# A change to a kernel

A Trainium2 kernel in raw Bass. Each change is traced through the code before it is run; then its result is given, and at the end why.

## The inputs

The reference program's inputs, by name, type and shape:

~~~text
x: float32 [4096, 128]
adj: float32 [4096, 4096]
L0_gnn_h0: float32 [4096, 128]
L0_gnn_a: float32 [256, 1]
L0_gnn_temp: float32 [5]
L1_gnn_weight: float32 [128, 128]
L1_gnn_bias: float32 [128]
L2_gnn_gcn_w: float32 [128, 128]
L2_gnn_gcn_b: float32 [128]
L2_gnn_ln_g: float32 [128]
L2_gnn_ln_b: float32 [128]
L2_gnn_w_in: float32 [128, 512]
L2_gnn_conv_w: float32 [256, 4]
L2_gnn_conv_b: float32 [256]
L2_gnn_w_xp: float32 [256, 40]
L2_gnn_w_dt: float32 [8, 256]
L2_gnn_b_dt: float32 [256]
L2_gnn_A_log: float32 [256, 16]
L2_gnn_D_skip: float32 [256]
L2_gnn_w_out: float32 [256, 128]
L3_gnn_W: float32 [128, 128]
L3_gnn_B: float32 [128]
~~~

## The kernel

This version passes the check below. Parts that the changes do not touch are left out, as marked.

~~~python
from contextlib import ExitStack
import concourse.bass as bass
from concourse import mybir
ALU = mybir.AluOpType
ACT = mybir.ActivationFunctionType
AX_X = mybir.AxisListType.X
F32, BF16, F16 = mybir.dt.float32, mybir.dt.bfloat16, mybir.dt.float16
F8, U8, I32 = mybir.dt.float8e4, mybir.dt.uint8, mybir.dt.int32
RMAX = bass.bass_isa.ReduceOp.max
P = 128
N = 4096
D = 128
NT = N // P
BANK = 512
COLS = D + 3
ALPHA = 0.2
THRESH = 1e-6
EPS = 1e-5
SUMSCALE = 16384.0
HALFMAX = 30000.0
ROWNORM = 11.32
SPREAD = 14.0
DI = 256
NH = DI // P
DS = 16
DTR = 8
KC = 4
T = 1024
NCH = N // T
TB = T // BANK
TPC = T // P
class Chain:
    def __init__(self, eng, sem):
        self.eng, self.sem, self.start, self.per = eng, sem, 0, None
    def begin(self, idx=0, per=None):
        self.idx, self.k = idx, 0
        self.per = self.per if per is None else per
    def __call__(self, ins):
        self.k += 1
        ins.then_inc(self.sem, 1)
        at = self.start + self.k
        if self.per is not None:
            at = at + self.idx * self.per
        self.eng.wait_ge(self.sem, at)
    def end(self):
        if self.per is None:
            self.per = self.k
        assert self.per == self.k
    def close(self, n=1):
        self.start += n * self.per
        self.per = None
def build(nc, A, out):
    ctx = ExitStack()
    with ctx:
        ctx.enter_context(nc.allow_non_contiguous_dma(reason="a few small vectors go to one element a partition"))
        sb = lambda n, s, d: ctx.enter_context(nc.sbuf_tensor(n, s, d))
        sem = lambda n: ctx.enter_context(nc.semaphore(n))
        xs = sb("xs", [P, NT, D], F32)
        feat = sb("feat", [P, NT, D], F32)
        y1 = sb("y1", [P, NT, 2 * COLS], F16)
        y2 = sb("y2", [P, NT, 2 * COLS], F16)
# ... lines 62 to 66 left out
        s1T = sb("s1T", [P, 2, N], F8)
        s2T = sb("s2T", [P, 2, N], F8)
# ... lines 69 to 74 left out
        coe = sb("coe", [P, 5], F32)
# ... lines 76 to 96 left out
        EE = sb("EE", [P, 2, NT], F32)
# ... lines 98 to 103 left out
        dsc = sb("dsc", [P, NT], F32)
        rden = sb("rden", [P, NT], F32)
        rsum = sb("rsum", [P, NT], F32)
        k2 = sb("k2", [P, NT], F32)
        g1 = sb("g1", [P, NT], F32)
        g2 = sb("g2", [P, NT], F32)
        sc = sb("sc", [P, 48], F32)
        stat = sb("stat", [P, 4], F32)
        red = sb("red", [P, 4], F32)
        ta = sb("ta", [P, 2, 2 * COLS], F32)
        tb = sb("tb", [P, 2 * COLS], F32)
        tc = sb("tc", [P, COLS + 9], F32)
        h0t = sb("h0t", [P, 2, D], F32)
# ... lines 117 to 124 left out
        xn = sb("xn", [P, 2, D], F32)
# ... lines 126 to 129 left out
        PS = ctx.enter_context(nc.psum_tensor("PS", [P, 8, BANK], F32))
        stS = nc.dram_tensor("scratch_s1T", [NT, P, N], U8).ap()
        stM = nc.dram_tensor("scratch_mT", [NT, P, N], U8).ap()
        f2d = nc.dram_tensor("scratch_f2", [1, N], F32).ap()
        bcd = nc.dram_tensor("scratch_bc", [2 * DS, N], F32).ap()
# ... lines 135 to 139 left out
        S = {n: sem(n) for n in (
# ... lines 141 to 150 left out
        def passed(eng):
            eng.sem_inc(S["pad"], 1)
        def rows(ap):
            return ap.rearrange("p a n -> p (a n)").bitcast(F32)[:, 0:4 * T].rearrange("p (k t) -> p k t", t=T)
# ... lines 155 to 163 left out
        BC = adjt[:, :, :].rearrange("p a n -> p (a n)").rearrange("p (s k t) -> p s k t", k=2, t=T)
        NB = 4
# ... lines 166 to 169 left out
        PER = NH * DS
        CR = {"m_h": 2, "m_dBu": NH * NB, "m_hC": NH * NB, "m_st": 4, "m_y": 2, "m_yg": 2 * NH, "m_o": 2, "m_yo": 2, "m_x3": 2,
              "m_bcS": 16, "m_out": 32}
        PE_AHEAD = {4: range(16), 8: [16], 9: [17], 10: [18], 11: [19], 14: [20], 15: [21], 18: [22], 19: [23]}
        ACT_AHEAD = {7: [0, 1], 12: [2, 3], 17: [4], **{20 + k // 2: [5 + k - 1, 5 + k] for k in range(1, 10, 2)}}
        DVE_AHEAD = {27 + k: [k] for k in range(4)}
        SYNC_AHEAD = 12
        EARLY = 4
        assert min(*PE_AHEAD, *ACT_AHEAD, *DVE_AHEAD) >= EARLY
        def halves(ap, a):
            if isinstance(a, int):
                return ap[:, NH * (a % 2):NH * (a % 2) + NH, :]
            return ap[:, bass.ds((a & 1) * NH, NH), :]
        def half(ap, a, h):
            if isinstance(a, int):
                return ap[:, NH * (a % 2) + h, :]
            return ap[:, bass.ds((a & 1) * NH + h, 1), :].rearrange("p o t -> p (o t)")
        def chunks(eng, ahead, parts, steps, tail, c0):
            for k in range(parts):
                ahead(k, c0, 0)
            steps(c0, 0, 0, EARLY, True)
            def chunk(c, a, more):
                steps(c, a, EARLY, PER, more)
                tail(c, a, more, lambda: steps(c + 1, a + 1, 0, EARLY, True) if more else None)
            with eng.Fori(0, NCH - 1) as a:
                chunk(a + c0 if c0 else a, a, True)
            chunk(c0 + NCH - 1, NCH - 1, False)
        def bank2(b):
            return PS[:, b:b + TB, :].rearrange("p b n -> p (b n)")
        def mamba_sync(q, c0):
            def ahead(k, c, a):
                q.wait_ge(S["m_dbcE"], c + 1)
                passed(q)
                q.dma_start(bcd[:, bass.ds(a * T, T)], dbcs[DTR:DTR + 2 * DS, :]).then_inc(S["m_bcS"], 16)
            def steps(c, a, lo, hi, more):
                if lo == 0:
                    q.wait_ge(S["m_bcS"], c * 16 + (CR["m_bcS"] + 16))
                for n in range(NB if lo else 0, DS if lo else NB):
                    q.wait_ge(S["m_dBu"], c * PER + NH * (n + 1))
                    q.wait_ge(S["m_hC"], c * PER + NH * (n + 1))
                    passed(q)
                    q.dma_start(BC[:, n % NB, :, :], bcd.rearrange("(k n) t -> n k t", k=2)[n, :, bass.ds(a * T, T)].partition_broadcast(P)).then_inc(S[f"m_BC{n % NB}"], 16)
                    if more and n == SYNC_AHEAD:
                        ahead(0, c + 1, a + 1)
            def tail(c, a, more, early):
                early()
                if not c0:
                    q.wait_ge(S["m_x3"], c + (CR["m_x3"] + 1))
                    passed(q)
                    q.dma_start(out.rearrange("(t p) d -> p t d", p=P)[:, bass.ds(a * TPC, TPC), :], zo).then_inc(S["m_out"], 16)
            chunks(q, ahead, 1, steps, tail, c0)
# ... lines 221 to 252 left out
            def steps(c, a, lo, hi, more):
                for i in range(lo, hi):
                    if more:
                        for k in PE_AHEAD.get(i, ()):
                            ahead(k, c + 1, a + 1)
                    h = i % NH
                    if i == 0:
                        p.wait_ge(S["m_yg"], c * NH + CR["m_yg"])
                    p.wait_ge(S["m_hC"], c * PER + (CR["m_hC"] + i + 1))
                    for b in range(TB):
                        ins = p.matmul(PS[:, TB * h + b, :], idf[:], hC[:, i % 2, b * BANK:(b + 1) * BANK], start=(i < NH), stop=(i >= PER - NH))
                    ins.then_inc(S["m_y"], 1)
            def tail(c, a, more, early):
                p.wait_ge(S["m_sp"], c * NH + (2 * NH if more else NH))
                p.wait_ge(S["m_yg"], c * NH + (CR["m_yg"] + NH))
                for t in range(TPC):
                    for h in range(NH):
                        ins = p.matmul(PS[:, 6 + t // 4, t % 4 * D:t % 4 * D + D], yg[:, h, t * P:(t + 1) * P], wout[:, h, :], start=(h == 0), stop=(h == NH - 1))
                ins.then_inc(S["m_yo"], 1)
                early()
            chunks(p, ahead, 24, steps, tail, c0)
        def mamba_scalar(s, ch, c0):
            def ahead(k, c, a):
# ... lines 276 to 291 left out
                else:
                    h, j = (k - 5) // 5, (k - 5) % 5
                    v_, w = bank2(4 + TB * h), half(dtu4, a, h)
                    if j == 0:
                        if h == 0:
                            ch.begin(a, 4 * NH)
                            s.wait_ge(S["m_x3"], c + (CR["m_x3"] - 1))
                            if not c0:
                                s.wait_ge(S["m_out"], c * 16 + (CR["m_out"] - 16))
                        s.wait_ge(S["m_dt"], c * NH + h + 1)
                        ch(s.activation(ex[:, h, :], v_, ACT.Abs, bias=bdt[:, h:h + 1]))
# ... lines 303 to 310 left out
                    else:
                        if h == 0:
                            s.wait_ge(S["m_dt"], c * NH + NH)
                            s.wait_ge(S["m_bcS"], c * 16 + (CR["m_bcS"] + 16))
                        passed(s)
                        s.activation(lnw[:, h, :], w, ACT.Ln).then_inc(S["m_sp"], 1)
                        if h == NH - 1:
                            ch.end()
            def steps(c, a, lo, hi, more):
                for i in range(lo, hi):
                    n, h = i // NH, i % NH
                    if i == 0:
                        s.wait_ge(S["m_dtu"], c + 1)
                    s.wait_ge(S["m_h"], c * PER + (i + 1))
                    passed(s)
                    s.activation(dA[:, i % 2, :], half(dt4, a, h), ACT.Exp, scale=Aneg[:, h, n:n + 1]).then_inc(S["m_dA"], 1)
                    if more:
                        for k in ACT_AHEAD.get(i, ()):
                            ahead(k, c + 1, a + 1)
            def tail(c, a, more, early):
                early()
                for r in range(1 if c0 else 2):
                    s.wait_ge(S["m_var"], (c - c0 if c0 else c) * (1 if c0 else 2) + (2 * NCH if c0 else 0) + r + 1)
                    s.activation(rstd8[:], mv8[:, :, 1], ACT.Sqrt, bias=sc[:, 12:13]).then_inc(S["m_std"], 1)
            chunks(s, ahead, 15, steps, tail, c0)
            ch.close(NCH)
        def mamba_gpsimd(g, c0):
            def steps(c, a, lo, hi, more):
                g.wait_ge(S["m_dtu"], c + 1)
                for i in range(lo, hi):
                    n, h = i // NH, i % NH
                    if h == 0:
                        g.wait_ge(S[f"m_BC{n % NB}"], c * (16 * DS // NB) + 16 * (n // NB + 1))
                    g.wait_ge(S["m_h"], c * PER + (i + 1))
                    passed(g)
                    g.tensor_tensor(dBu[:, i % 2, :], half(dtu4, a, h), BC[:, n % NB, 0, :], ALU.mult).then_inc(S["m_dBu"], 1)
            chunks(g, None, 0, steps, lambda c, a, more, early: early(), c0)
        def mamba_vector(v, ct, c0):
# ... lines 349 to 362 left out
            def steps(c, a, lo, hi, more):
                def readout(i):
                    n, h = i // NH, i % NH
                    v.wait_ge(S["m_h"], c * PER + (CR["m_h"] + i + 1))
                    v.tensor_copy(state[:, i:i + 1], hh[:, i % 4, T - 1:T]).then_inc(S["m_st"], 1)
                    if h == 0:
                        v.wait_ge(S[f"m_BC{n % NB}"], c * (16 * DS // NB) + 16 * (n // NB + 1))
                    v.wait_ge(S["m_y"], c * PER + (i + 1))
                    v.tensor_tensor(hC[:, i % 2, :], hh[:, i % 4, :], BC[:, n % NB, 1, :], ALU.mult).then_inc(S["m_hC"], 1)
                for i in range(lo, hi):
                    v.wait_ge(S["m_dA"], c * PER + i + 1)
                    v.wait_ge(S["m_dBu"], c * PER + (CR["m_dBu"] + i + 1))
                    v.wait_ge(S["m_st"], c * PER + (i + 1))
                    v.wait_ge(S["m_hC"], c * PER + (CR["m_hC"] + i - 3))
                    v.tensor_tensor_scan(hh[:, i % 4, :], dA[:, i % 2, :], dBu[:, i % 2, :], state[:, i:i + 1], ALU.mult, ALU.add).then_inc(S["m_h"], 1)
                    if more:
# ... lines 379 to 383 left out
            def tail(c, a, more, early):
                ct.begin(a, 1 + NH + 3 * (1 if c0 else 2))
                v.wait_ge(S["m_y"], c * PER + (CR["m_y"] + PER))
                for h in range(NH):
                    u_ = half(u4, a, h)
# ... lines 389 to 391 left out
                r = xs[:, bass.ds(a * TPC, TPC), :]
                v.wait_ge(S["m_yo"], c + (CR["m_yo"] + 1))
                ct(v.tensor_tensor(zt, PS[:, 6:8, :].rearrange("p b (t d) -> p (b t) d", d=D), r, ALU.add))
                v.sem_inc(S["m_o"], 1)
                for k in range(1 if c0 else 2):
# ... lines 397 to 402 left out
                    ins.then_inc(S["m_var"], 1)
                    v.wait_ge(S["m_std"], (c - c0 if c0 else c) * (1 if c0 else 2) + (2 * NCH if c0 else 0) + k + 1)
                    ct(v.reciprocal(rstd8[:], rstd8[:]))
                    for t in range(TPC):
# ... lines 407 to 417 left out
        GT = s1r[:, :, :].rearrange("p a n -> p (a n)").bitcast(F32)
        KEYS1, KEYS2, CONV, GCN, DIST = range(5)
        ASKS = [2, 2, 1, 1, 3]
        RHS = [xs, feat, feat, feat, feat]
        STEPS = [17, 14, 7, 6, 9]
        NEG = -9000000000000000.0
        def if_general(eng, body):
            eng.wait_ge(S["s_flag"], 1)
            r = eng.value_load(flag[0:1, 0:1])
            with eng.If(r > 0):
                eng.drain().then_inc(S["g_bar"], 1)
                eng.wait_ge(S["g_bar"], 5)
                body(eng)
        def general_sync(q):
            q.dma_start(xs[:, :, :], A["x"].rearrange("(t p) d -> p t d", p=P)).then_inc(S["g_in"], 16)
            q.dma_start(f2row[:, 0:N], f2d[0].partition_broadcast(P)).then_inc(S["g_in"], 16)
            q.dma_start(W3[:], A["L3_gnn_W"]).then_inc(S["g_in"], 16)
            q.dma_start(b3row[:], A["L3_gnn_B"].partition_broadcast(P)).then_inc(S["g_in"], 16)
            for m in range(5):
                if m == DIST:
                    mamba_sync(q, NCH)
                with q.Fori(0, NT) as it:
                    q.wait_ge(S["g_end"], it + (1 + m * NT))
                    passed(q)
                    if m == KEYS2:
                        q.dma_start(h0t[:, 0, :], h0_rows[bass.ds(it, 1)].rearrange("o p d -> (o p) d")).then_inc(S["g_adj"], 16)
                    q.dma_start(A0, adj_rows[bass.ds(it, 1)].rearrange("o p n -> (o p) n")).then_inc(S["g_adj"], 16)
                    if m == DIST:
                        q.wait_ge(S["g_fin"], it + 2)
                        passed(q)
                        q.dma_start(out_rows[bass.ds(it, 1)].rearrange("o p d -> (o p) d"), outt[:, 0, :]).then_inc(S["g_out"], 16)
            q.wait_ge(S["g_out"], 16 * NT)
        def general_pe(p):
            def product(m):
                with p.Fori(0, NT) as it:
                    p.wait_ge(S["g_rows"], it + (1 + m * NT))
                    for g in range(8):
                        if g >= 2:
                            p.wait_ge(S["g_trE"], it * 8 + (8 * m * NT + g - 1))
                        for k in range(4):
                            j = 4 * g + k
                            src = A0 if m in (CONV, GCN) else A1
                            ins = p.transpose(PS[:, 4 + g % 2, k * P:(k + 1) * P], src[:, j * P:(j + 1) * P], idf[:])
# ... lines 461 to 465 left out
                    if m == GCN:
                        p.wait_ge(S["g_hx"], it + 1)
                        p.transpose(PS[:, 6, 0:P], xn[:, 0, :], idf[:]).then_inc(S["g_hT"], 1)
            def project(k, W):
                with p.Fori(0, NT) as t:
                    p.wait_ge(S["g_px"], t + (1 + k * NT))
                    p.transpose(PS[:, 4, 0:P], xn[:, 0, :], idf[:]).then_inc(S["g_pT"], 1)
                    p.wait_ge(S["g_pE"], t + (1 + k * NT))
                    p.matmul(PS[:, 5, 0:D], xTt[:, 0, :], W[:], start=True, stop=True).then_inc(S["g_py"], 1)
# ... lines 475 to 484 left out
        def general_scalar(s, ch):
# ... lines 486 to 488 left out
                    def asked():
                        asks[0] += 1
                        s.wait_ge(S["g_ask"], it * ASKS[m] + asks[0])
# ... lines 492 to 511 left out
            def project(k):
                with s.Fori(0, NT) as t:
                    s.wait_ge(S["g_pT"], t + (1 + k * NT))
                    s.activation(xTt[:, 0, :], PS[:, 4, 0:P], ACT.Copy).then_inc(S["g_pE"], 1)
            product(KEYS1)
            product(KEYS2)
            s.wait_ge(S["g_fin"], 1)
            s.activation(dsc[:], dinv[:], ACT.Sqrt).then_inc(S["g_std"], 1)
            project(0)
            product(CONV)
# ... lines 522 to 526 left out
        def general_gpsimd(g):
            mamba_gpsimd(g, NCH)
        def general_vector(v, ct, norm):
            row = lambda ap, t: ap[:, bass.ds(t, 1), :].rearrange("p o d -> p (o d)")
            z = tb[:, 0:D]
# ... lines 532 to 537 left out
                    def ask(ins):
                        asks[0] += 1
                        ins.then_inc(S["g_ask"], 1)
                        v.wait_ge(S["g_did"], it * ASKS[m] + (base + asks[0]))
# ... lines 542 to 654 left out
        block = ctx.enter_context(nc.Block())
        def tiles(eng, step, n=NT, lag=0):
            head = 4 if lag else 2
            for it in range(head):
                step(it, it % 2, it)
            with eng.Fori(head // 2, n // 2) as i:
                step(i * 2, 0, None)
                step(i * 2 + 1, 1, None)
            for it in range(n, n + lag):
                step(it, it % 2, it)
        @block.sync
        def _(q):
            q.dma_start(xs[:, :, :], A["x"].rearrange("(t p) d -> p t d", p=P)).then_inc(S["s_x"], 16)
            q.dma_start(acol[:], A["L0_gnn_a"].rearrange("(k d) o -> d (k o)", k=2)).then_inc(S["s_x"], 16)
            q.dma_start(adjt[:, 0, :], adj_rows[0]).then_inc(S["adj0"], 16)
# ... lines 670 to 692 left out
            def step(it, par, static):
                q.wait_ge(S["a_s1E"], 4 * (it + 1))
                passed(q)
                q.dma_start(stS[bass.ds(it, 1)].rearrange("o p n -> (o p) n"), s1T[:, par, :].bitcast(U8)).then_inc(S[f"a_stS{par}"], 16)
                q.dma_start(stM[bass.ds(it, 1)].rearrange("o p n -> (o p) n"), mT[:, par, :].bitcast(U8)).then_inc(S[f"a_stM{par}"], 16)
                if static is None or static < NT - 2:
                    q.wait_ge(S["a_s1"], it + 1)
                    passed(q)
                    q.dma_start(adjt[:, par, :], adj_rows[bass.ds(it + 2, 1)].rearrange("o p n -> (o p) n")).then_inc(S[f"adj{par}"], 16)
# ... lines 702 to 711 left out
            def step(it, par, static):
                if static == 0:
                    q.wait_ge(S["a_prod"], NT)
                    q.wait_ge(S["a_s2"], NT)
                elif static == 1:
                    pass
                else:
                    q.wait_ge(S["b_prod"], it - 1)
                passed(q)
                q.dma_start(s1T[:, par, :].bitcast(U8), stS[bass.ds(it, 1)].rearrange("o p n -> (o p) n")).then_inc(S[f"b_ldS{par}"], 16)
                q.dma_start(mT[:, par, :].bitcast(U8), stM[bass.ds(it, 1)].rearrange("o p n -> (o p) n")).then_inc(S[f"b_ldM{par}"], 16)
                if static is None or static >= 2:
                    q.wait_ge(S["b_x1"], it - 1)
                passed(q)
                q.dma_start(h0t[:, par, :], h0_rows[bass.ds(it, 1)].rearrange("o p d -> (o p) d")).then_inc(S[f"b_h{par}"], 16)
            tiles(q, step)
            for st, prev in (("c", "b"), ("d", "c")):
                def step(it, par, static):
                    if static == 0:
                        q.wait_ge(S[prev + "_prod"], NT)
                    elif static != 1:
                        q.wait_ge(S[st + "_prod"], it - 1)
                    passed(q)
                    q.dma_start(mT[:, par, :].bitcast(U8), stM[bass.ds(it, 1)].rearrange("o p n -> (o p) n")).then_inc(S[f"{st}_ldM{par}"], 16)
                tiles(q, step)
            mamba_sync(q, 0)
            q.wait_ge(S["m_out"], CR["m_out"] + 16 * NCH)
            q.wait_ge(S["s_f2d"], 16)
            if_general(q, general_sync)
        @block.tensor
        def _(p):
            p.wait_ge(S["s_id"], 4)
            p.wait_ge(S["s_x"], 32)
            for t in range(NT):
                g = t // 4
                if t % 4 == 0 and g >= 2:
                    p.wait_ge(S["s_xT"], g - 1)
                ins = p.transpose(PS[:, g % 2, (t % 4) * P:(t % 4 + 1) * P], xs[:, t, :], idf[:])
                if t % 4 == 3:
                    ins.then_inc(S["s_tr0"], 1)
            p.wait_ge(S["s_xT"], NT // 4)
            p.wait_ge(S["s_col"], 1)
            for b in range(8):
                ins = p.matmul(PS[:, b, :], a2rep[:], xT[:, b * BANK:(b + 1) * BANK], start=True, stop=True)
                ins.then_inc(S["s_f"], 1)
            p.wait_ge(S["s_fc"], 8)
            for t in range(NT):
                ins = p.matmul(PS[:, 0, 2 * t:2 * t + 2], xT[:, t * P:(t + 1) * P], acol[:], start=True, stop=True)
            ins.then_inc(S["s_f"], 1)
            p.wait_ge(S["p_w"], 1)
            p.matmul(PS[:, 1, 0:2 * D], ones[:], tb[:, 0:2 * D], start=True, stop=True).then_inc(S["s_f"], 1)
            p.wait_ge(S["s_y0"], 1)
            def step(it, par, static):
                if static is None or static < NT:
                    p.wait_ge(S[f"adj{par}"], 16 * (it // 2 + 1) if static is not None else 16 * (it - par) // 2 + 16)
                    for g in range(8):
                        if static != 0 or g >= 2:
                            p.wait_ge(S["a_adjE"], 8 * it + g - 1)
                        for k in range(4):
                            j = 4 * g + k
                            ins = p.transpose(PS[:, 4 + g % 2, k * P:(k + 1) * P], adjt[:, par, j * P:(j + 1) * P], idf[:])
                        ins.then_inc(S["a_adjT"], 1)
                    p.wait_ge(S["a_s1"], it + 1)
                    for g in range(4):
                        if static != 0 or g >= 2:
                            p.wait_ge(S["a_s1E"], 4 * it + g - 1)
                        bank = PS[:, 6 + g % 2, :].bitcast(BF16)
                        for k in range(8):
                            j = 8 * g + k
                            ins = p.transpose(bank[:, k * P:(k + 1) * P], s1r[:, par, j * P:(j + 1) * P], idb[:])
                        ins.then_inc(S["a_s1Tp"], 1)
                if static is None or static >= 1:
                    op = 1 - par
                    p.wait_ge(S["a_s1E"], 4 * it)
                    if static is None or static >= 3:
                        p.wait_ge(S["a_tail"], it - 2)
                    passed(p)
                    for j in range(NT):
                        p.matmul(PS[:, 2 * op, 0:2 * COLS], s1T[:, op, j * P:(j + 1) * P], y1[:, j, :], start=(j == 0), stop=(j == NT - 1))
                    p.wait_ge(S["a_s2"], it)
                    passed(p)
                    for j in range(NT):
                        ins = p.matmul(PS[:, 2 * op + 1, 0:2 * COLS], s2T[:, op, j * P:(j + 1) * P], y2[:, j, :], start=(j == 0), stop=(j == NT - 1))
                    ins.then_inc(S["a_prod"], 1)
            tiles(p, step, lag=1)
            def step(it, par, static):
                if static == 0:
                    p.wait_ge(S["a_spl"], NT)
                    p.wait_ge(S["a_low"], NT)
                if static is None or static < NT:
                    p.wait_ge(S[f"b_ldS{par}"], (it - par) * 8 + 16)
                    if static is None or static >= 2:
                        p.wait_ge(S["b_tail"], it - 1)
                    passed(p)
                    for j in range(NT):
                        p.matmul(PS[:, 2 * par, 0:2 * D], s1T[:, par, j * P:(j + 1) * P], y1b[:, j, :], start=(j == 0), stop=(j == NT - 1))
                    p.wait_ge(S["b_s2"], it + 1)
                    passed(p)
                    for j in range(NT):
                        ins = p.matmul(PS[:, 2 * par + 1, 0:2 * D], s2T[:, par, j * P:(j + 1) * P], y2b[:, j, :], start=(j == 0), stop=(j == NT - 1))
                    ins.then_inc(S["b_prod"], 1)
                if static is None or static >= 2:
                    project("b", W1, it - 2, par)
            def project(st, W, t, par):
                p.wait_ge(S[st + "_x1" if st == "b" else st + "_x"], t + 1)
                if st == "d" and t is not None:
                    p.wait_ge(S["d_xTe"], t)
                p.transpose(PS[:, 4, 0:P], xn[:, par, :], idf[:]).then_inc(S[st + "_xTp"], 1)
                if W is not None:
                    p.wait_ge(S[st + "_xTe"], t + 1)
                    p.wait_ge(S[st + "_low"], t)
                    p.matmul(PS[:, 5, 0:D], xTt[:, par, :], W[:], start=True, stop=True).then_inc(S[st + "_y"], 1)
            tiles(p, step, lag=2)
            for st, W, y, prev in (("c", Wg, y1, "b"), ("d", None, y2, "c")):
                def step(it, par, static):
                    if static == 0:
                        p.wait_ge(S[prev + "_hi"], NT)
                        p.wait_ge(S[prev + "_low"], NT)
                    if static is None or static < NT:
                        p.wait_ge(S[f"{st}_ldM{par}"], (it - par) * 8 + 16)
                        if static is None or static >= 2:
                            p.wait_ge(S[st + "_x"], it - 1)
                        passed(p)
                        for j in range(NT):
                            ins = p.matmul(PS[:, par, 0:2 * D], mT[:, par, j * P:(j + 1) * P], y[:, j, 0:2 * D], start=(j == 0), stop=(j == NT - 1))
                        ins.then_inc(S[st + "_prod"], 1)
                    if static is None or static >= 2:
                        project(st, W, it - 2, par)
# ... lines 840 to 844 left out
        def _(g):
# ... lines 846 to 852 left out
            def step(it, par, static):
                g.wait_ge(S["a_s1E"], 4 * it + 4)
                if static is None or static >= 2:
                    g.wait_ge(S["a_prod"], it - 1)
                passed(g)
                g.tensor_tensor(s2T[:, par, :], mT[:, par, :], s1T[:, par, :], ALU.subtract, saturate=False).then_inc(S["a_s2"], 1)
            tiles(g, step)
            g.wait_ge(S["s_red"], 3)
            g.partition_all_reduce(stat[:], red[:], P, RMAX).then_inc(S["s_red"], 1)
            for st, x in (("b", "b_x1"), ("c", "c_x")):
                def step(it, par, static):
                    g.wait_ge(S[x], it + 1)
                    g.tensor_copy(xs[:, bass.ds(it, 1), :].rearrange("p o d -> p (o d)"), xn[:, par, :]).then_inc(S[st + "_cp"], 1)
                tiles(g, step)
            mamba_gpsimd(g, 0)
            if_general(g, general_gpsimd)
        @block.scalar
        def _(s):
# ... lines 871 to 895 left out
            def step(it, par, static):
                if static is None or static < NT:
                    for g in range(8):
                        s.wait_ge(S["a_adjT"], 8 * it + g + 1)
                        if g == 0 and (static is None or static >= 2):
                            s.wait_ge(S[f"a_stM{par}"], (it - par) * 8)
                            s.wait_ge(S["a_s2"], it - 1)
                        passed(s)
                        s.activation(mT[:, par, g * BANK:(g + 1) * BANK], PS[:, 4 + g % 2, :], ACT.Copy, saturate=False).then_inc(S["a_adjE"], 1)
                    for g in range(4):
                        s.wait_ge(S["a_s1Tp"], 4 * it + g + 1)
                        if g == 0 and (static is None or static >= 2):
                            s.wait_ge(S[f"a_stS{par}"], (it - par) * 8)
                            s.wait_ge(S["a_prod"], it - 1)
                        passed(s)
                        s.activation(s1T[:, par, g * 1024:(g + 1) * 1024], PS[:, 6 + g % 2, :].bitcast(BF16), ACT.Copy, saturate=False).then_inc(S["a_s1E"], 1)
                if static is None or static >= 2:
                    t = it - 2
                    s.wait_ge(S["a_prod"], it - 1)
                    if static is None or static >= 4:
                        s.wait_ge(S["a_tail"], it - 3)
                    s.activation(ta[:, par, :], PS[:, 2 * par, 0:2 * COLS], ACT.Copy, scale=Ea[:, bass.ds(t, 1)]).then_inc(S["a_ta"], 1)
                    s.wait_ge(S["a_feat"], it - 1)
                    f = feat[:, bass.ds(t, 1), :].rearrange("p o d -> p (o d)")
                    s.activation(y1b[:, bass.ds(t, 1), 0:D].rearrange("p o d -> p (o d)"), f, ACT.Copy, scale=Es2[:, 0, bass.ds(t, 1)])
                    s.activation(y2b[:, bass.ds(t, 1), 0:D].rearrange("p o d -> p (o d)"), f, ACT.Copy, scale=Es2[:, 1, bass.ds(t, 1)]).then_inc(S["a_spl"], 1)
            tiles(s, step, lag=2)
            s.wait_ge(S["s_ex"], 2)
            s.activation(dsc[:], dinv[:], ACT.Sqrt).then_inc(S["s_exd"], 1)
            def rstd_step(st, t, par):
                s.wait_ge(S[st + "_var"], t + 1)
                s.activation(rstd[:, par:par + 1], mv[:, 1:2], ACT.Sqrt, bias=sc[:, 12:13]).then_inc(S[st + "_std"], 1)
            def evac_xT(st, t, par, scale):
                s.wait_ge(S[st + "_xTp"], t + 1)
                s.activation(xTt[:, par, :], PS[:, 4, 0:P], ACT.Copy).then_inc(S[st + "_xTe"], 1)
                s.wait_ge(S[st + "_y"], t + 1)
            def step(it, par, static):
                if static is None or static < NT:
                    s.wait_ge(S["b_prod"], it + 1)
                    if static is None or static >= 2:
                        s.wait_ge(S["b_tail"], it - 1)
                    s.activation(ta[:, par, 0:2 * D], PS[:, 2 * par, 0:2 * D], ACT.Copy, scale=g1[:, bass.ds(it, 1)]).then_inc(S["b_ta"], 1)
                    rstd_step("b", it, par)
                if static is None or static >= 2:
                    t, op = it - 2, par
                    evac_xT("b", t, op, None)
                    s.activation(y1[:, bass.ds(t, 1), 0:D].rearrange("p o d -> p (o d)"), PS[:, 5, 0:D], ACT.Copy, scale=dsc[:, bass.ds(t, 1)]).then_inc(S["b_hi"], 1)
            tiles(s, step, lag=2)
            def step(it, par, static):
                if static is None or static < NT:
                    s.wait_ge(S["c_prod"], it + 1)
                    if static is None or static >= 2:
                        s.wait_ge(S["c_x"], it - 1)
                    s.activation(ta[:, par, 0:D], PS[:, par, D:2 * D], ACT.Copy).then_inc(S["c_ta"], 1)
                    rstd_step("c", it, par)
                if static is None or static >= 2:
                    t, op = it - 2, par
                    evac_xT("c", t, op, None)
                    s.activation(y2[:, bass.ds(t, 1), 0:D].rearrange("p o d -> p (o d)"), PS[:, 5, 0:D], ACT.Copy, scale=sc[:, 11:12]).then_inc(S["c_hi"], 1)
            tiles(s, step, lag=2)
            def step(it, par, static):
                if static is None or static < NT:
                    s.wait_ge(S["d_prod"], it + 1)
                    if static is None or static >= 2:
                        s.wait_ge(S["d_x"], it - 1)
                    s.activation(ta[:, par, 0:D], PS[:, par, D:2 * D], ACT.Copy, scale=sc[:, 13:14]).then_inc(S["d_ta"], 1)
                    rstd_step("d", it, par)
                if static is None or static >= 2:
                    t = it - 2
                    s.wait_ge(S["d_xTp"], t + 1)
                    s.activation(h2T[:, bass.ds(t * P + 3, P)], PS[:, 4, 0:P], ACT.Identity, scale=lng[:, 0:1], bias=lnb[:, 0:1]).then_inc(S["d_xTe"], 1)
# ... lines 967 to 970 left out
        def _(v):
# ... lines 972 to 1030 left out
            ct = Chain(v, S["g_chain"])
            def row(ap, t):
                return ap[:, bass.ds(t, 1), :].rearrange("p o d -> p (o d)")
            def step(it, par, static):
                if static is None or static < NT:
                    ch.begin(it)
                    v.wait_ge(S[f"adj{par}"], (it - par) * 8 + 16)
                    if static is None or static >= 2:
                        v.wait_ge(S["a_s1Tp"], 4 * (it - 1))
                    ch(v.scalar_tensor_tensor(out=s1r[:, par, :], in0=adjt[:, par, :], scalar=0.0, in1=adjt[:, par, :],
                                              op0=ALU.is_gt, op1=ALU.not_equal, accum_out=cnt[:, bass.ds(it, 1)]))
                    v.scalar_tensor_tensor(out=s1r[:, par, :], in0=f2row[:, 0:N], scalar=nf1[:, bass.ds(it, 1)], in1=adjt[:, par, :],
                                           op0=ALU.is_gt, op1=ALU.mult).then_inc(S["a_s1"], 1)
                    ch.end()
                if static is None or static >= 2:
                    t = it - 2
                    one = lambda ap: ap[:, bass.ds(t, 1)]
                    ct.begin(t)
                    Bq = PS[:, 2 * par + 1, 0:2 * COLS]
                    v.wait_ge(S["a_ta"], it - 1)
                    taq = ta[:, par, :]
                    sq = slice(D + 1, D + 2 + COLS, COLS)
                    ct(v.scalar_tensor_tensor(out=tb[:], in0=Bq, scalar=one(Eb), in1=taq, op0=ALU.mult, op1=ALU.add))
                    ct(v.tensor_scalar(tc[:, 0:2], taq[:, sq], one(Ea), None, ALU.mult))
                    ct(v.scalar_tensor_tensor(out=tc[:, 2:4], in0=Bq[:, sq], scalar=one(Eb2), in1=tc[:, 0:2], op0=ALU.mult, op1=ALU.add))
                    ct(v.tensor_copy(tc[:, 6:7], Bq[:, D + 2:D + 3]))
                    ct(v.tensor_tensor(one(deg), PS[:, 2 * par, D + 2:D + 3], tc[:, 6:7], ALU.add))
                    ct(v.tensor_tensor(tc[:, 4:5], tc[:, 2:3], tc[:, 3:4], ALU.add))
                    v.sem_inc(S["a_tail"], 1)
                    ct(v.tensor_tensor(tc[:, 8:8 + D + 1], tb[:, 0:D + 1], tb[:, COLS:COLS + D + 1], ALU.add))
                    ct(v.reciprocal(one(rden), tc[:, 8 + D:9 + D]))
                    ct(v.tensor_scalar(tc[:, 5:6], tc[:, 4:5], one(rden), 0.5 * SUMSCALE, ALU.mult, ALU.mult))
                    ct(v.tensor_scalar(one(rsum), tc[:, 5:6], one(rden), None, ALU.mult))
                    ct(v.tensor_tensor(tc[:, 4:5], sc[:, 22:23], one(rsum), ALU.subtract))
                    ct(v.tensor_tensor(tc[:, 5:6], sc[:, 4:5], one(rden), ALU.mult))
                    ct(v.tensor_scalar(tb[:, 0:D], row(xs, t), tc[:, 4:5], None, ALU.mult))
                    ct(v.scalar_tensor_tensor(out=tb[:, 0:D], in0=tc[:, 8:8 + D], scalar=tc[:, 5:6], in1=tb[:, 0:D], op0=ALU.mult, op1=ALU.add))
                    ct(v.tensor_scalar(tb[:, D:2 * D], tb[:, 0:D], -THRESH, THRESH, ALU.max, ALU.min))
                    v.tensor_tensor(row(feat, t), tb[:, 0:D], tb[:, D:2 * D], ALU.subtract).then_inc(S["a_feat"], 1)
                    v.wait_ge(S["a_spl"], it - 1)
                    for k, y in ((0, y1b), (1, y2b)):
                        ct(v.scalar_tensor_tensor(out=y[:, bass.ds(t, 1), D:2 * D].rearrange("p o d -> p (o d)"), in0=row(feat, t), scalar=Es2[:, k, bass.ds(t, 1)],
                                                  in1=y[:, bass.ds(t, 1), 0:D].rearrange("p o d -> p (o d)"), op0=ALU.mult, op1=ALU.subtract))
                    v.sem_inc(S["a_low"], 1)
                    ct.end()
# ... lines 1076 to 1085 left out
            v.tensor_scalar(flag[:], stat[:, 0:1], 0.5, None, ALU.is_gt).then_inc(S["s_flag"], 1)
            ct(v.tensor_scalar(g1[:], rden[:], sc[:, 5:6], None, ALU.mult))
            ct(v.tensor_tensor(g2[:], g1[:], Eb[:], ALU.mult))
            ct(v.tensor_tensor(g1[:], g1[:], Ea[:], ALU.mult))
            ct(v.tensor_scalar(k2[:], rsum[:], coe[:, 1:2], sc[:, 25:26], ALU.mult, ALU.add))
            ct(v.tensor_scalar(dinv[:], deg[:], 1.0, None, ALU.add))
            v.sem_inc(S["s_ex"], 1)
            v.wait_ge(S["s_exd"], 2)
            ct(v.reciprocal(dinv[:], dsc[:]))
            ct(v.tensor_scalar(dsc[:], dinv[:], sc[:, 10:11], None, ALU.mult))
            ct(v.tensor_scalar(deg[:], dinv[:], sc[:, 8:9], None, ALU.mult))
            v.sem_inc(S["s_ex"], 1)
            ct.end(); ct.close()
            def norm(st, z, dst, par, inc):
                ct(v.bn_stats(bn6[:], z))
                passed(v)
                v.bn_aggr(mv[:], bn6[:]).then_inc(S[st + "_var"], 1)
                v.wait_ge(S[st + "_std"], inc)
                ct(v.reciprocal(rstd[:, par:par + 1], rstd[:, par:par + 1]))
                return v.tensor_scalar(dst, z, mv[:, 0:1], rstd[:, par:par + 1], ALU.subtract, ALU.mult)
            def stepB(it, par, static):
                one = lambda ap: ap[:, bass.ds(it, 1)]
                if static is None or static < NT:
                    masks(it, par, static)
                    ct.begin(it)
                    v.wait_ge(S["b_ta"], it + 1)
                    ct(v.scalar_tensor_tensor(out=tb[:, 0:2 * D], in0=PS[:, 2 * par + 1, 0:2 * D], scalar=one(g2), in1=ta[:, par, 0:2 * D], op0=ALU.mult, op1=ALU.add))
                    v.sem_inc(S["b_tail"], 1)
                    ct(v.tensor_tensor(tb[:, 0:D], tb[:, 0:D], tb[:, D:2 * D], ALU.add))
                    ct(v.scalar_tensor_tensor(out=tb[:, D:2 * D], in0=tb[:, 0:D], scalar=sc[:, 27:28], in1=row(feat, it), op0=ALU.mult, op1=ALU.add))
                    ct(v.scalar_tensor_tensor(out=tb[:, 0:D], in0=tb[:, 0:D], scalar=coe[:, 1:2], in1=row(xs, it), op0=ALU.mult, op1=ALU.add))
                    ct(v.scalar_tensor_tensor(out=tb[:, 0:D], in0=tb[:, D:2 * D], scalar=one(k2), in1=tb[:, 0:D], op0=ALU.mult, op1=ALU.add))
                    v.wait_ge(S[f"b_h{par}"], (it - par) * 8 + 16)
                    ct(v.scalar_tensor_tensor(out=tb[:, 0:D], in0=h0t[:, par, :], scalar=sc[:, 26:27], in1=tb[:, 0:D], op0=ALU.mult, op1=ALU.add))
                    if static is None or static >= 2:
                        v.wait_ge(S["b_xTp"], it - 1)
                        v.wait_ge(S["b_cp"], it - 1)
                    norm("b", tb[:, 0:D], xn[:, par, :], par, it + 1).then_inc(S["b_x1"], 1)
                    v.wait_ge(S["b_x1"], it + 1)
                    ct.end()
                if static is None or static >= 2:
                    lowpart("b", y1, feat, dsc, it - 2)
            def masks(it, par, static):
                v.wait_ge(S[f"b_ldS{par}"], (it - par) * 8 + 16)
                v.wait_ge(S[f"b_ldM{par}"], (it - par) * 8 + 16)
                if static is None or static >= 2:
                    v.wait_ge(S["b_prod"], it - 1)
                passed(v)
                v.tensor_tensor(s2T[:, par, :], mT[:, par, :], s1T[:, par, :], ALU.subtract, saturate=False).then_inc(S["b_s2"], 1)
            def lowpart(st, y, keep, scale, t):
                v.wait_ge(S[st + "_hi"], t + 1)
                sca = scale[:, bass.ds(t, 1)] if keep is not None else scale
                hi = y[:, bass.ds(t, 1), 0:D].rearrange("p o d -> p (o d)")
                low = y[:, bass.ds(t, 1), D:2 * D].rearrange("p o d -> p (o d)")
                if keep is not None:
                    v.tensor_scalar(row(keep, t), PS[:, 5, 0:D], sca, None, ALU.mult)
                v.scalar_tensor_tensor(out=low, in0=PS[:, 5, 0:D], scalar=sca, in1=hi, op0=ALU.mult, op1=ALU.subtract).then_inc(S[st + "_low"], 1)
            tiles(v, stepB, lag=2)
            ct.close(NT)
            def stepC(it, par, static):
                if static is None or static < NT:
                    ct.begin(it)
                    if static == 0:
                        v.wait_ge(S["b_cp"], NT)
                    v.wait_ge(S["c_ta"], it + 1)
                    ct(v.tensor_tensor(tb[:, 0:D], ta[:, par, 0:D], row(feat, it), ALU.add))
                    ct(v.tensor_tensor(tb[:, 0:D], PS[:, par, 0:D], tb[:, 0:D], ALU.add))
                    ct(v.scalar_tensor_tensor(out=tb[:, 0:D], in0=tb[:, 0:D], scalar=deg[:, bass.ds(it, 1)], in1=row(xs, it), op0=ALU.mult, op1=ALU.add))
                    ct(v.tensor_tensor(tb[:, 0:D], tb[:, 0:D], b1row[:], ALU.add))
                    if static is None or static >= 2:
                        v.wait_ge(S["c_xTp"], it - 1)
                        v.wait_ge(S["c_cp"], it - 1)
                    norm("c", tb[:, 0:D], xn[:, par, :], par, it + 1).then_inc(S["c_x"], 1)
                    v.wait_ge(S["c_x"], it + 1)
                    ct.end()
                if static is None or static >= 2:
                    lowpart("c", y2, None, sc[:, 11:12], it - 2)
            tiles(v, stepC, lag=2)
            ct.close(NT)
            def stepD(it, par, static):
                ct.begin(it)
                v.wait_ge(S["d_ta"], it + 1)
                ct(v.scalar_tensor_tensor(out=tb[:, 0:D], in0=PS[:, par, 0:D], scalar=sc[:, 13:14], in1=ta[:, par, 0:D], op0=ALU.mult, op1=ALU.add))
                ct(v.tensor_tensor(tb[:, 0:D], tb[:, 0:D], bgrow[:], ALU.add))
                ct(v.tensor_scalar(tb[:, 0:D], tb[:, 0:D], 0.0, None, ALU.max))
                if static is None or static >= 2:
                    v.wait_ge(S["d_xTp"], it - 1)
                norm("d", tb[:, 0:D], xn[:, par, :], par, it + 1).then_inc(S["d_x"], 1)
                v.wait_ge(S["d_x"], it + 1)
                ct.end()
# ... lines 1176 to 1185 left out
_INS = ['x', 'adj', 'L0_gnn_h0', 'L0_gnn_a', 'L0_gnn_temp', 'L1_gnn_weight', 'L1_gnn_bias', 'L2_gnn_gcn_w', 'L2_gnn_gcn_b', 'L2_gnn_ln_g', 'L2_gnn_ln_b', 'L2_gnn_w_in', 'L2_gnn_conv_w', 'L2_gnn_conv_b', 'L2_gnn_w_xp', 'L2_gnn_w_dt', 'L2_gnn_b_dt', 'L2_gnn_A_log', 'L2_gnn_D_skip', 'L2_gnn_w_out', 'L3_gnn_W', 'L3_gnn_B']
_OUTS = [((4096, 128), 'float32')]
def kernel(**inputs):
# ... lines 1189 to 1194 left out
    for name in _INS:
        a = _np.ascontiguousarray(inputs[name])
        arrays[f"in_{name}_dram"] = a
        args[name] = nc.dram_tensor(f"in_{name}_dram", a.shape, _mybir.dt.from_np(a.dtype), kind="ExternalInput").ap()
    shape, dtype = _OUTS[0]
    out = nc.dram_tensor("out_0_dram", shape, _mybir.dt.from_np(_np.dtype(dtype)), kind="ExternalOutput").ap()
# ... lines 1201 to 1204 left out
~~~

## The check

Each version is built for the chip and then run in the instruction-level simulator with its race detector on. The run must end, and the outputs must be finite and agree with the reference within bounds. A version can fail by a data race, a semaphore race, a deadlock, NaN or inf, wrong values, a read of memory that it has not written, or a refusal by the build. The simulator fills memory that was never written with NaN and refuses most reads of bytes that still belong to an earlier tile.

## Change 1, to the kernel above

~~~diff
--- before.py
+++ after.py
@@ -436,6 +436,8 @@
             for m in range(5):
                 if m == DIST:
                     mamba_sync(q, NCH)
+                    q.wait_ge(S["m_dBu"], CR["m_dBu"] + 2 * NCH * PER)
+                    q.wait_ge(S["m_hC"], CR["m_hC"] + 2 * NCH * PER)
                 with q.Fori(0, NT) as it:
                     q.wait_ge(S["g_end"], it + (1 + m * NT))
                     passed(q)
@@ -762,17 +764,30 @@
             p.matmul(PS[:, 1, 0:2 * D], ones[:], tb[:, 0:2 * D], start=True, stop=True).then_inc(S["s_f"], 1)
             p.wait_ge(S["s_y0"], 1)
             def step(it, par, static):
-                if static is None or static < NT:
+                new, old = static is None or static < NT, static is None or static >= 1
+                op = 1 - par
+                if new:
                     p.wait_ge(S[f"adj{par}"], 16 * (it // 2 + 1) if static is not None else 16 * (it - par) // 2 + 16)
-                    for g in range(8):
+                for g in range(8):
+                    if new:
                         if static != 0 or g >= 2:
                             p.wait_ge(S["a_adjE"], 8 * it + g - 1)
                         for k in range(4):
                             j = 4 * g + k
                             ins = p.transpose(PS[:, 4 + g % 2, k * P:(k + 1) * P], adjt[:, par, j * P:(j + 1) * P], idf[:])
                         ins.then_inc(S["a_adjT"], 1)
+                    if old:
+                        if g == 0:
+                            p.wait_ge(S["a_s1E"], 4 * it)
+                            if static is None or static >= 3:
+                                p.wait_ge(S["a_tail"], it - 2)
+                            passed(p)
+                        for j in range(4 * g, 4 * g + 4):
+                            p.matmul(PS[:, 2 * op, 0:2 * COLS], s1T[:, op, j * P:(j + 1) * P], y1[:, j, :], start=(j == 0), stop=(j == NT - 1))
+                if new:
                     p.wait_ge(S["a_s1"], it + 1)
-                    for g in range(4):
+                for g in range(4):
+                    if new:
                         if static != 0 or g >= 2:
                             p.wait_ge(S["a_s1E"], 4 * it + g - 1)
                         bank = PS[:, 6 + g % 2, :].bitcast(BF16)
@@ -780,18 +795,13 @@
                             j = 8 * g + k
                             ins = p.transpose(bank[:, k * P:(k + 1) * P], s1r[:, par, j * P:(j + 1) * P], idb[:])
                         ins.then_inc(S["a_s1Tp"], 1)
-                if static is None or static >= 1:
-                    op = 1 - par
-                    p.wait_ge(S["a_s1E"], 4 * it)
-                    if static is None or static >= 3:
-                        p.wait_ge(S["a_tail"], it - 2)
-                    passed(p)
-                    for j in range(NT):
-                        p.matmul(PS[:, 2 * op, 0:2 * COLS], s1T[:, op, j * P:(j + 1) * P], y1[:, j, :], start=(j == 0), stop=(j == NT - 1))
-                    p.wait_ge(S["a_s2"], it)
-                    passed(p)
-                    for j in range(NT):
-                        ins = p.matmul(PS[:, 2 * op + 1, 0:2 * COLS], s2T[:, op, j * P:(j + 1) * P], y2[:, j, :], start=(j == 0), stop=(j == NT - 1))
+                    if old:
+                        if g == 0:
+                            p.wait_ge(S["a_s2"], it)
+                            passed(p)
+                        for j in range(8 * g, 8 * g + 8):
+                            ins = p.matmul(PS[:, 2 * op + 1, 0:2 * COLS], s2T[:, op, j * P:(j + 1) * P], y2[:, j, :], start=(j == 0), stop=(j == NT - 1))
+                if old:
                     ins.then_inc(S["a_prod"], 1)
             tiles(p, step, lag=1)
             def step(it, par, static):
@@ -1104,27 +1114,30 @@
                 ct(v.reciprocal(rstd[:, par:par + 1], rstd[:, par:par + 1]))
                 return v.tensor_scalar(dst, z, mv[:, 0:1], rstd[:, par:par + 1], ALU.subtract, ALU.mult)
             def stepB(it, par, static):
-                one = lambda ap: ap[:, bass.ds(it, 1)]
                 if static is None or static < NT:
                     masks(it, par, static)
-                    ct.begin(it)
-                    v.wait_ge(S["b_ta"], it + 1)
-                    ct(v.scalar_tensor_tensor(out=tb[:, 0:2 * D], in0=PS[:, 2 * par + 1, 0:2 * D], scalar=one(g2), in1=ta[:, par, 0:2 * D], op0=ALU.mult, op1=ALU.add))
-                    v.sem_inc(S["b_tail"], 1)
-                    ct(v.tensor_tensor(tb[:, 0:D], tb[:, 0:D], tb[:, D:2 * D], ALU.add))
-                    ct(v.scalar_tensor_tensor(out=tb[:, D:2 * D], in0=tb[:, 0:D], scalar=sc[:, 27:28], in1=row(feat, it), op0=ALU.mult, op1=ALU.add))
-                    ct(v.scalar_tensor_tensor(out=tb[:, 0:D], in0=tb[:, 0:D], scalar=coe[:, 1:2], in1=row(xs, it), op0=ALU.mult, op1=ALU.add))
-                    ct(v.scalar_tensor_tensor(out=tb[:, 0:D], in0=tb[:, D:2 * D], scalar=one(k2), in1=tb[:, 0:D], op0=ALU.mult, op1=ALU.add))
-                    v.wait_ge(S[f"b_h{par}"], (it - par) * 8 + 16)
-                    ct(v.scalar_tensor_tensor(out=tb[:, 0:D], in0=h0t[:, par, :], scalar=sc[:, 26:27], in1=tb[:, 0:D], op0=ALU.mult, op1=ALU.add))
-                    if static is None or static >= 2:
-                        v.wait_ge(S["b_xTp"], it - 1)
-                        v.wait_ge(S["b_cp"], it - 1)
-                    norm("b", tb[:, 0:D], xn[:, par, :], par, it + 1).then_inc(S["b_x1"], 1)
-                    v.wait_ge(S["b_x1"], it + 1)
-                    ct.end()
-                if static is None or static >= 2:
-                    lowpart("b", y1, feat, dsc, it - 2)
+                if static is None or 1 <= static <= NT:
+                    tailB(it - 1, 1 - par, static is None or static >= 3)
+                if static is None or static >= 3:
+                    lowpart("b", y1, feat, dsc, it - 3)
+            def tailB(t, par, ringed):
+                one = lambda ap: ap[:, bass.ds(t, 1)]
+                ct.begin(t)
+                v.wait_ge(S["b_ta"], t + 1)
+                ct(v.scalar_tensor_tensor(out=tb[:, 0:2 * D], in0=PS[:, 2 * par + 1, 0:2 * D], scalar=one(g2), in1=ta[:, par, 0:2 * D], op0=ALU.mult, op1=ALU.add))
+                v.sem_inc(S["b_tail"], 1)
+                ct(v.tensor_tensor(tb[:, 0:D], tb[:, 0:D], tb[:, D:2 * D], ALU.add))
+                ct(v.scalar_tensor_tensor(out=tb[:, D:2 * D], in0=tb[:, 0:D], scalar=sc[:, 27:28], in1=row(feat, t), op0=ALU.mult, op1=ALU.add))
+                ct(v.scalar_tensor_tensor(out=tb[:, 0:D], in0=tb[:, 0:D], scalar=coe[:, 1:2], in1=row(xs, t), op0=ALU.mult, op1=ALU.add))
+                ct(v.scalar_tensor_tensor(out=tb[:, 0:D], in0=tb[:, D:2 * D], scalar=one(k2), in1=tb[:, 0:D], op0=ALU.mult, op1=ALU.add))
+                v.wait_ge(S[f"b_h{par}"], (t - par) * 8 + 16)
+                ct(v.scalar_tensor_tensor(out=tb[:, 0:D], in0=h0t[:, par, :], scalar=sc[:, 26:27], in1=tb[:, 0:D], op0=ALU.mult, op1=ALU.add))
+                if ringed:
+                    v.wait_ge(S["b_xTp"], t - 1)
+                    v.wait_ge(S["b_cp"], t - 1)
+                norm("b", tb[:, 0:D], xn[:, par, :], par, t + 1).then_inc(S["b_x1"], 1)
+                v.wait_ge(S["b_x1"], t + 1)
+                ct.end()
             def masks(it, par, static):
                 v.wait_ge(S[f"b_ldS{par}"], (it - par) * 8 + 16)
                 v.wait_ge(S[f"b_ldM{par}"], (it - par) * 8 + 16)
@@ -1140,7 +1153,7 @@
                 if keep is not None:
                     v.tensor_scalar(row(keep, t), PS[:, 5, 0:D], sca, None, ALU.mult)
                 v.scalar_tensor_tensor(out=low, in0=PS[:, 5, 0:D], scalar=sca, in1=hi, op0=ALU.mult, op1=ALU.subtract).then_inc(S[st + "_low"], 1)
-            tiles(v, stepB, lag=2)
+            tiles(v, stepB, lag=3)
             ct.close(NT)
             def stepC(it, par, static):
                 if static is None or static < NT:
~~~

### Trace

1. Hunks in the diff's order.
 - `general_sync`: two waits on `m_dBu` and `m_hC` after `mamba_sync(q, NCH)`.
 - Stage A PE step: the products of tile it-1 (banks 2*op and 2*op+1, `s1T`, `s2T`, `y1`, `y2`) are interleaved with tile it's transposes (banks 4 to 7). The waits on `a_s1E`, `a_tail` and `a_s2` move with them.
 - `stepB`: `masks(it)` stays, the tail becomes `tailB(it - 1, 1 - par, ...)`, and `lowpart` moves to it-3.
 - The stage B vector loop goes from `lag=2` to `lag=3`.

2. General waits. The values are 8 + 2\*4\*32 = 264 for both semaphores, with `CR` = NH\*NB = 8. Can 264 be reached? GpSimd increments `m_dBu` once per i, 32 a chunk over 8 chunks, which is 256. `CR` is the credit that existing waits such as `c * PER + (CR["m_dBu"] + i + 1)` already assume; at c=7, i=31 that wait asks 224+8+32 = 264. The PE's own `m_hC` wait also asks 264 for its last matmul. Both are therefore exactly the final totals. The queue's remaining work is the DIST loads and the output stores, which do not feed the recurrence in printed code. general_vector is left out.

3. Stage A shape of the loop. `tiles(p, step, lag=1)` runs static 0 to 3, Fori it=4 to 31, then static 32.
 - it=0: `new` only, so no product runs.
 - it=1: op=0, product of tile 0 into banks 0 and 1.
 - it=32: par=0, op=1, `old` only, product of tile 31 into banks 2 and 3; `ins` comes from the last matmul.
 - First loop: j = 4g..4g+3 for g=0..7 covers 0..31. Second loop: 8g..8g+7 for g=0..3 covers 0..31.
 - `start` falls at j=0 and `stop` at j=31 in each. One `a_prod` is raised per step, 32 in all.

4. Do the interleaved transposes disturb the open accumulation? The Trainium skill's PSUM page says a `first_mm` matmul or a transpose clears bits only in its own 2 KiB bank and the quadrants it writes. Transposes use banks 4, 5, 6 and 7; products use 0 to 3. In the first loop only bank 2*op is open, in the second only bank 2*op+1. The sums survive.

5. Bank reuse at a middle trip, it=6, op=1. Product 5 writes banks 2 and 3, last used by tile 3. The PE waits `a_tail` >= 4, so tails 0..3 have passed. The vector raises `a_tail` after waiting `a_ta` and after its chained reads of `Bq`, `Bq[:, sq]` and `PS[:, 2 * par, D + 2:D + 3]`. Both readers are therefore done. For it=1 and 2 there is no tail wait: banks 0 to 3 were last written before `s_f`, and the PE passed `s_fc` and `s_y0`, as in the old order.

6. Operands read earlier. Product it-1 waits `a_s1E` >= 4*it, so all four pieces of `s1T[op]` are written. `s2T[op]` keeps `a_s2` >= it. The scalar engine overwrites `s1T[par]` at step it only after `a_prod` >= it-1, meaning products through it-2; the other half is the one being read. Are `y1` and `y2` ready? Their writers are left out. The first product now passes `s_y0`, `a_s1` >= 1 and `a_s1E` >= 4 instead of `a_s1` >= 2 as well. The extra `a_s1` only marked a second mask from the vector queue, which is FIFO, so no setup write hangs on it in the printed lines.

7. Deadlock in stage A: the PE now stalls at g=0 of step it, before transposes 1..7. `a_s1E` >= 4*it is scalar step it-1, whose transposes all went out in PE step it-1; that scalar step waits `a_prod` >= it-2, products through it-3, finished in PE step it-2. `a_tail` >= it-2 is vector step it-1 with t=it-3: it needs `a_ta` >= it-2 from scalar step it-1, again satisfied. That vector step's masks need `a_s1Tp` >= 4*(it-2), the transposes through it-3. In the second loop, transposes g>=2 need scalar `s1T` pieces of step it, which wait `a_prod` >= it-1, products through it-2, done in PE step it-1. `a_s2` >= it is GpSimd step it-1, needing `a_s1E` >= 4*it and `a_prod` >= it-2. Every edge points to work already issued.

8. Is `adjt[par]` overwritten while being transposed? The sync queue first waits `a_s1E` >= 4*(it+1), which needs the `s1r` transposes issued after every `adjt` transpose of that tile. TensorE matmuls complete in program order, as the skill's TensorE page states, so the reads are over.

9. Stage B indices. lag=3 gives static 0..3, it=4..31, then 32, 33, 34. Masks run for 0..31. Tails run at it=1..32, covering t=0..31. `lowpart` runs at it=3..34, covering t=0..31. Parity: it=32 has par 0, so tail 31 gets 1. At dynamic it=2i, t=2i-1, par 1, the `b_h1` wait is (2i-2)*8+16 = 16i, the count after the load of odd tile 2i-1. `ringed` is false at t=0,1 and true from t=2. `ct.begin(t)` starts at t=0 with `per` None, `end` sets it, and 32 tails match `ct.close(NT)`.

10. Deadlock in stage B at step s. `masks(s)` needs `b_prod` >= s-1, product s-2; that needs `b_tail` >= s-3 and `b_s2` >= s-1, both earlier. `tailB(s-1)` needs `b_ta` >= s: product s-1 needs `b_tail` >= s-2, tails through s-3, done in vector step s-2. PE step s-1 then runs project(s-3), needing `b_x1` >= s-2 (vector step s-2) and `b_low` >= s-3 (lowparts through s-4, at the end of vector step s-1). Scalar step s-1 gives `b_std` >= s after `b_var`, then evacuates s-3 and raises `b_hi` >= s-2, which is just what `lowpart(s-3)` awaits. PE project(s-2) in step s needs `b_low` >= s-2, raised by that lowpart, which needs only PE step s-1. At the end, PE step 33's project(31) awaits `b_low` >= 31, lowparts through 30, at vector step 33; vector step 34 then takes 31. No cycle appears.

11. Stage B memory. Two tiles now overlap: could product t+2 overwrite banks before tail t? It waits `b_tail` >= t+1, and so does `ta`. `h0t[par]` reloads after `b_x1` >= it-1, the tail of it-2. `xn[par]` is guarded by `b_xTp` and `b_cp` >= t-1. `mT`/`s1T` reload after `b_prod` >= it-1, which follows `b_s2`. `feat` row it-3 is overwritten after tail it-3 read it. Bank 5 keeps `b_low` before the next matmul. `masks` uses none of `tb`, `mv` or `rstd`. Stage C's PE start waits `b_low` >= 32, after every tail.

12. Weighing. No fault was found; new operands and dtypes are the old ones. The riskiest new access is the earlier product write into banks 2*op and 2*op+1 during transposes, closed by `p.wait_ge(S["a_tail"], it - 2)`. The remaining doubt is in left-out writers of `y1`/`y2` and the general branch. The forecast is a pass.

Verdict before the run: it passes the check (chance of passing: 90 in 100).

### Result

The version passed the check.

## Why change 1 passed

A near version deadlocked:

~~~text
DeadlockException: Deadlock detected!
simulate(): machine quiescent with 7 timeline(s) still parked — deadlock:
  The program has branches, so an instruction said to be still to come may never run.
  Core 0: DVE is stuck at I-8133 (EventSemaphore, just before kernel.py:1147): b_ldS0 (Sem139) is 256 and must be >= 272. Everything found on this core that adds to it has run; SP I-170 (DMACopy, kernel.py:723) is the last in program order.
[cut]
~~~

From that version to this one:

~~~diff
--- before.py
+++ after.py
@@ -1115,28 +1115,28 @@
                 return v.tensor_scalar(dst, z, mv[:, 0:1], rstd[:, par:par + 1], ALU.subtract, ALU.mult)
             def stepB(it, par, static):
-                one = lambda ap: ap[:, bass.ds(it, 1)]
-                if static == 0:
-                    masks(0, 0, 0)
                 if static is None or static < NT:
-                    if static is None or static < NT - 1:
-                        masks(it + 1, 1 - par, None if static is None else static + 1)
-                    ct.begin(it)
-                    v.wait_ge(S["b_ta"], it + 1)
-                    ct(v.scalar_tensor_tensor(out=tb[:, 0:2 * D], in0=PS[:, 2 * par + 1, 0:2 * D], scalar=one(g2), in1=ta[:, par, 0:2 * D], op0=ALU.mult, op1=ALU.add))
-                    v.sem_inc(S["b_tail"], 1)
-                    ct(v.tensor_tensor(tb[:, 0:D], tb[:, 0:D], tb[:, D:2 * D], ALU.add))
-                    ct(v.scalar_tensor_tensor(out=tb[:, D:2 * D], in0=tb[:, 0:D], scalar=sc[:, 27:28], in1=row(feat, it), op0=ALU.mult, op1=ALU.add))
-                    ct(v.scalar_tensor_tensor(out=tb[:, 0:D], in0=tb[:, 0:D], scalar=coe[:, 1:2], in1=row(xs, it), op0=ALU.mult, op1=ALU.add))
-                    ct(v.scalar_tensor_tensor(out=tb[:, 0:D], in0=tb[:, D:2 * D], scalar=one(k2), in1=tb[:, 0:D], op0=ALU.mult, op1=ALU.add))
-                    v.wait_ge(S[f"b_h{par}"], (it - par) * 8 + 16)
-                    ct(v.scalar_tensor_tensor(out=tb[:, 0:D], in0=h0t[:, par, :], scalar=sc[:, 26:27], in1=tb[:, 0:D], op0=ALU.mult, op1=ALU.add))
-                    if static is None or static >= 2:
-                        v.wait_ge(S["b_xTp"], it - 1)
-                        v.wait_ge(S["b_cp"], it - 1)
-                    norm("b", tb[:, 0:D], xn[:, par, :], par, it + 1).then_inc(S["b_x1"], 1)
-                    v.wait_ge(S["b_x1"], it + 1)
-                    ct.end()
-                if static is None or static >= 2:
-                    lowpart("b", y1, feat, dsc, it - 2)
+                    masks(it, par, static)
+                if static is None or 1 <= static <= NT:
+                    tailB(it - 1, 1 - par, static is None or static >= 3)
+                if static is None or static >= 3:
+                    lowpart("b", y1, feat, dsc, it - 3)
+            def tailB(t, par, ringed):
+                one = lambda ap: ap[:, bass.ds(t, 1)]
+                ct.begin(t)
+                v.wait_ge(S["b_ta"], t + 1)
+                ct(v.scalar_tensor_tensor(out=tb[:, 0:2 * D], in0=PS[:, 2 * par + 1, 0:2 * D], scalar=one(g2), in1=ta[:, par, 0:2 * D], op0=ALU.mult, op1=ALU.add))
+                v.sem_inc(S["b_tail"], 1)
+                ct(v.tensor_tensor(tb[:, 0:D], tb[:, 0:D], tb[:, D:2 * D], ALU.add))
+                ct(v.scalar_tensor_tensor(out=tb[:, D:2 * D], in0=tb[:, 0:D], scalar=sc[:, 27:28], in1=row(feat, t), op0=ALU.mult, op1=ALU.add))
+                ct(v.scalar_tensor_tensor(out=tb[:, 0:D], in0=tb[:, 0:D], scalar=coe[:, 1:2], in1=row(xs, t), op0=ALU.mult, op1=ALU.add))
+                ct(v.scalar_tensor_tensor(out=tb[:, 0:D], in0=tb[:, D:2 * D], scalar=one(k2), in1=tb[:, 0:D], op0=ALU.mult, op1=ALU.add))
+                v.wait_ge(S[f"b_h{par}"], (t - par) * 8 + 16)
+                ct(v.scalar_tensor_tensor(out=tb[:, 0:D], in0=h0t[:, par, :], scalar=sc[:, 26:27], in1=tb[:, 0:D], op0=ALU.mult, op1=ALU.add))
+                if ringed:
+                    v.wait_ge(S["b_xTp"], t - 1)
+                    v.wait_ge(S["b_cp"], t - 1)
+                norm("b", tb[:, 0:D], xn[:, par, :], par, t + 1).then_inc(S["b_x1"], 1)
+                v.wait_ge(S["b_x1"], t + 1)
+                ct.end()
             def masks(it, par, static):
                 v.wait_ge(S[f"b_ldS{par}"], (it - par) * 8 + 16)
@@ -1154,5 +1154,5 @@
                     v.tensor_scalar(row(keep, t), PS[:, 5, 0:D], sca, None, ALU.mult)
                 v.scalar_tensor_tensor(out=low, in0=PS[:, 5, 0:D], scalar=sca, in1=hi, op0=ALU.mult, op1=ALU.subtract).then_inc(S[st + "_low"], 1)
-            tiles(v, stepB, lag=2)
+            tiles(v, stepB, lag=3)
             ct.close(NT)
             def stepC(it, par, static):
~~~

The easiest place to break is the last trip of the vector engine's stage B loop. `tiles` runs its `Fori` over it = 4 to 31 with `static=None`, so a guard on `static` cannot exclude the last trip alone.

The near version called `masks(it + 1, 1 - par, None if static is None else static + 1)` under `static is None or static < NT - 1`. At it=31 that is `masks(32, 0, None)`, whose first wait is `v.wait_ge(S[f"b_ldS{par}"], (it - par) * 8 + 16)` = 32\*8+16 = 272. The sync queue loads 32 tiles, 16 per parity, at 16 each: 256. The message says exactly this: `b_ldS0` "is 256 and must be >= 272", and everything that adds to it has run.

This version calls `masks(it, par, static)` with the loop's own index. The largest even tile is 30, asking 30\*8+16 = 256, the final count; tile 31 asks the same on `b_ldS1`. The overlap comes instead from running `tailB(it - 1, 1 - par, ...)` late. `1 <= static <= NT` and `tiles(v, stepB, lag=3)` put trips 32 to 34 in static code, where guards work, so tails and lowparts cover 0 to 31.

The deciding rule comes from the code's loop bounds; the message confirms the count.

On a chip. No chip run of this version is shown, and a pass in the simulator leaves that open.

The trace in hindsight. The forecast was right. Step 9 decided it: masks for 0 to 31, tails at it=1 to 32, lowparts at it=3 to 34, all of which recount correctly. It worked out the `b_h1` count but not that of `b_ldS`, which the near version overran. Step 10 rightly closed the cross-engine cycle through `b_low`, `b_hi` and `b_x1`. Step 6 rested on left-out writers of `y1` and `y2`, and step 2 on the general branch, whose vector part is left out. The pass settles the `y1`/`y2` doubt for the simulator; whether the general branch was taken is not shown.

To carry over. When work in a software-pipelined loop is shifted by one trip, evaluate every shifted index at the last dynamic trip, where a guard `static is None or ...` is always true, and compare its wait with the total its producers ever add.
